# A change to a kernel

A Trainium2 kernel in Tile for eight cores. Each change is traced through the code before it is run; then its result is given, and at the end why.

## The inputs

From the reference program:

~~~python
kernel_name = 'mk_seq_postln_d1_jaxref_r4_702da6'
_drawn_inputs = setup_float32
def setup_float32(seed: int=0):
    np.random.seed(seed)
    _w = jnp.asarray
    def _L0_attn_setup():
        import jax, jax.numpy as jnp
        import numpy as np
        B, T, D = (4, 512, 256)
        def ste_sign(x):
            return jax.lax.stop_gradient(jnp.sign(x) - x) + x
        key = jax.random.key(0)
        kx, kq, kk, kv = jax.random.split(key, 4)
        return {'x': jax.random.normal(kx, (B, T, D), dtype=jnp.float32), 'bv_q': jax.random.normal(kq, (D,), dtype=jnp.float32) * 0.02, 'bv_k': jax.random.normal(kk, (D,), dtype=jnp.float32) * 0.02, 'bv_v': jax.random.normal(kv, (D,), dtype=jnp.float32) * 0.02}
    _L0_attn_in = _L0_attn_setup()
    def _L0_ffn_setup():
        import math
        import jax, jax.numpy as jnp
        import numpy as np
        CAPACITY_FACTOR = 1.25
        key = jax.random.key(0)
        ks = jax.random.split(key, 5)
        B, S, H, F, E = (4, 1024, 256, 256, 32)
        scale_in = 1.0 / math.sqrt(H)
        scale_mid = 1.0 / math.sqrt(F)
        return {'x': jax.random.normal(ks[0], (B, S, H), dtype=jnp.float32), 'w_router': jax.random.normal(ks[1], (H, E), dtype=jnp.float32) * scale_in, 'w_gate': jax.random.normal(ks[2], (E, H, F), dtype=jnp.float32) * scale_in, 'w_up': jax.random.normal(ks[3], (E, H, F), dtype=jnp.float32) * scale_in, 'w_down': jax.random.normal(ks[4], (E, F, H), dtype=jnp.float32) * scale_mid}
    _L0_ffn_in = _L0_ffn_setup()
    _d = {'L0_attn_x': _L0_attn_in['x'], 'L0_attn_bv_q': _L0_attn_in['bv_q'], 'L0_attn_bv_k': _L0_attn_in['bv_k'], 'L0_attn_bv_v': _L0_attn_in['bv_v'], 'L0_ffn_w_router': _L0_ffn_in['w_router'], 'L0_ffn_w_gate': _L0_ffn_in['w_gate'], 'L0_ffn_w_up': _L0_ffn_in['w_up'], 'L0_ffn_w_down': _L0_ffn_in['w_down']}
    _x0 = _d['L0_attn_x']
    _d['L0_attn_x'] = jax.random.normal(jax.random.fold_in(jax.random.key(0), 1), (4, 2048, 256), dtype=_x0.dtype)
    del _x0
    return _d
def setup_float32(seed=0):
    import zlib
    import numpy as np
    out = dict(_drawn_inputs(seed))
    spreads = {}
    factors = {}
    for name, (base, spread) in spreads.items():
        noise = np.random.default_rng([zlib.crc32(name.encode()), seed]).standard_normal(out[name].shape)
        drawn = base * np.exp(spread * noise) if base else spread * noise
        out[name] = jnp.asarray(drawn.astype(out[name].dtype))
    for name, factor in factors.items():
        out[name] = (out[name] * factor).astype(out[name].dtype)
    return out
def setup_inputs():
    return {k: jnp.asarray(v).astype(jnp.bfloat16) for k, v in setup_float32(0).items()}
~~~

## The kernel

This version passes the check below.

~~~python
from concourse import mybir
from concourse.libnrt import PhysicalAddress, get_dma_mask_from_physical, logical_to_physical_core_id
import concourse.bass as bass
G = [list(range(8))]
BF = mybir.dt.bfloat16
F16 = mybir.dt.float16
F32 = mybir.dt.float32
I32 = mybir.dt.int32
U32 = mybir.dt.uint32
ALU = mybir.AluOpType
AF = mybir.ActivationFunctionType
ET = mybir.EngineType
AX = mybir.AxisListType
EPS = 1e-5
MAGIC = 1.5 * 2.0**23
TINY = 2.0**-126
W = 52
NX = 9
NS = 512
NG = 2
ARMS = 512
CAP = 320.0
def input_shard_spec():
    return {"L0_attn_x": (("core_a", "core_b"), None, None)}
def kernel(tc, ins, outs):
    nc = tc.nc
    out = outs[0]
    x = ins["L0_attn_x"]
    bvq, bvk, bvv = ins["L0_attn_bv_q"], ins["L0_attn_bv_k"], ins["L0_attn_bv_v"]
    wr_d = ins["L0_ffn_w_router"]
    with (
        tc.sbuf_pool(name="keep", bufs=1) as keep,
        tc.psum_pool(name="ps", bufs=1) as ps,
    ):
        def bank_y(shape, dt, name):
            return ps.tile(shape, dt, name=name, tag="y", bufs=4)
        def bank_s(shape, dt, name):
            return ps.tile(shape, dt, name=name, tag="s", bufs=3)
        def bank_m(shape, dt, name):
            return ps.tile(shape, dt, name=name, tag="m", bufs=1)
        def kt(shape, dt, name):
            return keep.tile(shape, dt, name=name)
        wts = kt([128, 3, 32, 2, 256], BF, "wts")
        hb = kt([128, 8, 256], BF, "hb")
        logit = kt([128, 8, 32], F32, "logit")
        og = kt([128, 8, 2, 32], BF, "og")
        mx = kt([128, 8, 8], F32, "mx")
        mi = kt([128, 8, 8], U32, "mi")
        pk = kt([128, 40], F32, "pk")
        gpk = kt([128, 8, 40], F32, "gpk")
        slot = kt([128, 8], F32, "slot")
        ident = kt([128, 128], BF, "ident")
        identf = kt([16, 16], F32, "identf")
        ones = kt([128, 128], BF, "ones")
        ustr = kt([128, 128], BF, "ustr")
        usib = kt([128, 128], BF, "usib")
        dif = kt([128, 128], F32, "dif")
        maskb = kt([128, 192], BF, "maskb")
        iot8 = kt([128, 8], F32, "iot8")
        iotp = kt([128, 8], F32, "iotp")
        iot8h = kt([128, 8], F32, "iot8h")
        iote = kt([128, 32], F32, "iote")
        ioteu = kt([128, 32], U32, "ioteu")
        pidc = kt([128, 1], F32, "pidc")
        pc = kt([128, 1], F32, "pc")
        bc = kt([128, 1], F32, "bc")
        wcol = kt([128, 1], F32, "wcol")
        wc2 = kt([128, 1], F32, "wc2")
        sp = kt([128, 4], F32, "sp")
        io16 = kt([128, NS], F16, "io16")
        bef = kt([128, 8], F32, "bef")
        same = kt([128, 8], F32, "same")
        odd = kt([128, 8], F32, "odd")
        rsa = kt([128, 8], F32, "rsa")
        nba = kt([128, 8], F32, "nba")
        zero32 = kt([128, 32], F32, "zero32")
        wr = kt([128, 2, 32], BF, "wr")
        cq = kt([128, 2], F32, "cq")
        bvec = kt([128, 2, 2], BF, "bvec")
        early_cm = tc.sbuf_pool(name="early", bufs=1)
        early = early_cm.__enter__()
        xs = early.tile([128, 16, 256], BF, name="xs")
        vv = early.tile([128, 16, 256], BF, name="vv")
        st = early.tile([128, 2, 2048], BF, name="st")
        qt = early.tile([128, 2, 1024], BF, name="qt")
        mval = early.tile([128, 192], F32, name="mval")
        bvb = early.tile([128, 256], BF, name="bvb")
        xq = early.tile([128, 8, 256], BF, name="xq")
        man = tc.manual_schedule(engines={ET.PE, ET.Activation, ET.DVE, ET.Pool})
        man.__enter__()
        nc.scalar.dma_start(out=bvec[:, 0], in_=bvq[:].rearrange("(h p) -> p h", p=128))
        nc.scalar.dma_start(out=bvec[:, 1], in_=bvk[:].rearrange("(h p) -> p h", p=128))
        nc.gpsimd.dma_start(out=bvb[:], in_=bvv[:].rearrange("(o d) -> o d", o=1).to_broadcast([128, 256]))
        nc.vector.memset(ones[:], 1.0)
        warm = kt([128, 1], F32, "warm")
        nc.vector.memset(warm[:], 0.0)
        epsc = kt([128, 1], F32, "epsc")
        nc.vector.memset(epsc[:], EPS / 4)
        nc.sync.dma_start(out=wr[:], in_=wr_d[:].rearrange("(h p) e -> p h e", p=128))
        nc.scalar.activation(warm[:], warm[:], AF.Sigmoid)
        nc.gpsimd.iota(dif[:], pattern=[[1, 128]], base=0, channel_multiplier=-1, allow_small_or_imprecise_dtypes=True)
        nc.vector.tensor_scalar(ident[:], dif[:], 0.0, None, op0=ALU.is_equal)
        def load_x(c):
            nc.sync.dma_start(
                out=xs[:, 4 * c : 4 * c + 4],
                in_=x[0, 512 * c : 512 * c + 512].rearrange("(k p) d -> p k d", p=128),
            )
        for c in range(4):
            load_x(c)
        apar = nc.scalar.partition_id() & 1
        for c in range(2):
            nc.scalar.dma_start(
                out=xq[:, 4 * c : 4 * c + 4],
                in_=x[0].rearrange("(j a two) d -> two a j d", two=2, a=128)[bass.ds(apar, 1)].rearrange("o a j d -> (o a) j d")[:, 4 * c : 4 * c + 4],
            )
        for e4 in range(8):
            for m, nm in enumerate(("L0_ffn_w_gate", "L0_ffn_w_up", "L0_ffn_w_down")):
                nc.sync.dma_start(
                    out=wts[:, m, 4 * e4 : 4 * e4 + 4],
                    in_=ins[nm][4 * e4 : 4 * e4 + 4].rearrange("e (c p) f -> p e c f", p=128),
                )
        wu = bank_m([128, 128], F32, "wu")
        for _ in range(36):
            nc.tensor.matmul(wu[:], ones[:], ones[:], start=True, stop=True)
        ppid = nc.gpsimd.partition_id()
        vpar = nc.vector.partition_id() & 1
        def iota(t, pattern, mult, base=0):
            nc.gpsimd.iota(t, pattern=pattern, base=base, channel_multiplier=mult, allow_small_or_imprecise_dtypes=True)
        def sign_inplace(o, i, eng=nc.vector):
            eng.tensor_scalar(o, i, -TINY, TINY, op0=ALU.max, op1=ALU.min)
            eng.tensor_scalar(o, o, 1.0 / TINY, None, op0=ALU.mult)
        sgs, tps = {}, {}
        def prep_sign(c):
            sgs[c] = early.tile([128, 4, 256], BF, name="sg", bufs=2)
            sign_inplace(sgs[c][:], xs[:, 4 * c : 4 * c + 4])
        def prep_tr(c):
            tps[c] = [bank_s([128, 4, 128], BF, "tp") for _ in range(2)]
            for h in range(2):
                for k in range(4):
                    nc.tensor.transpose(tps[c][h][:, k], sgs[c][:, k, 128 * h : 128 * h + 128], ident[:])
                o = st[:, h, 512 * c : 512 * c + 512]
                i = tps[c][h][:].rearrange("p k t -> p (k t)")
                if h == 0:
                    nc.scalar.copy(o, i)
                else:
                    nc.vector.tensor_copy(o, i)
        def prep_q(c, h):
            o = qt[:, h, 256 * c : 256 * c + 256]
            par = apar if h == 0 and c < 2 else vpar
            i = st[:, h, 512 * c : 512 * c + 512].rearrange("p (i two) -> p two i", two=2)[:, bass.ds(par, 1)].rearrange("p o i -> p (o i)")
            if h == 0 and c < 2:
                nc.scalar.activation(o, i, AF.Copy, scale=cq[:, h : h + 1])
            else:
                nc.vector.tensor_scalar(o, i, cq[:, h : h + 1], None, op0=ALU.mult)
        def prep_v(c):
            for k in range(4):
                nc.gpsimd.tensor_tensor(vv[:, 4 * c + k], xs[:, 4 * c + k], bvb[:], op=ALU.mult)
        iota(iot8[:], [[1, 8]], 0)
        iota(iotp[:], [[0, 4], [1, 2]], 0)
        iota(mval[:], [[2, 192]], -1, base=-128)
        nc.gpsimd.tensor_copy(pidc[:], iot8[:, bass.ds(ppid, 1)])
        nc.gpsimd.tensor_copy(pc[:], iotp[:, bass.ds(ppid, 1)])
        nc.gpsimd.tensor_scalar(mval[:], mval[:], pc[:], 0.0, op0=ALU.add, op1=ALU.is_lt)
        nc.gpsimd.tensor_scalar(maskb[:], mval[:], -30000.0, None, op0=ALU.mult)
        sign_inplace(bvb[:], bvb[:], nc.gpsimd)
        nc.vector.memset(zero32[:], 0.0)
        nc.vector.tensor_scalar(ustr[:], dif[:], 0.0, None, op0=ALU.is_gt)
        nc.vector.tensor_scalar(identf[:], dif[0:16, 0:16], 0.0, None, op0=ALU.is_equal)
        prep_sign(0)
        prep_sign(1)
        sign_inplace(bvec[:], bvec[:])
        nc.vector.tensor_tensor(cq[:], bvec[:, 0], bvec[:, 1], op=ALU.mult)
        prep_tr(0)
        prep_q(0, 1)
        prep_tr(1)
        prep_q(0, 0)
        prep_q(1, 0)
        prep_q(1, 1)
        prep_v(0)
        prep_v(1)
        def consts():
            iota(iote[:], [[1, 32]], 0)
            iota(ioteu[:], [[1, 32]], 0)
            iota(wcol[:], [[1, 1]], 1)
            iota(sp[:], [[128, 4]], 1)
            iota(iot8h[:], [[1, 4], [0, 2]], 0)
            iota(io16[:], [[1, NS]], 0)
            for _ in range(11):
                yield
            nc.vector.tensor_scalar(wc2[:], wcol[:], -float(W), -float(W + NS), op0=ALU.mult, op1=ALU.add)
            nc.vector.tensor_scalar(bc[:], pidc[:], pc[:], 0.5, op0=ALU.subtract, op1=ALU.mult)
            nc.vector.tensor_scalar(usib[:], dif[:], pc[:], 0.0, op0=ALU.add, op1=ALU.is_gt)
            nc.vector.tensor_scalar(bef[:], iot8h[:], bc[:], None, op0=ALU.is_lt)
            nc.vector.tensor_scalar(same[:], iot8h[:], bc[:], None, op0=ALU.is_equal)
            nc.vector.tensor_scalar(odd[:], iot8[:], pidc[:], None, op0=ALU.not_equal)
            nc.vector.tensor_tensor(same[:], same[:], odd[:], op=ALU.mult)
        def rstd(mv, n, eps, y, nb):
            eng = nc.gpsimd
            v = keep.tile([128, n], F32, name=f"rv{n}", bufs=2)
            t = keep.tile([128, n], F32, name=f"rt{n}", bufs=2)
            nm = keep.tile([128, n], F32, name=f"rm{n}", bufs=2)
            eng.tensor_scalar(v[:], mv[:, :, 1], eps, None, op0=ALU.add)
            eng.tensor_scalar(nm[:], mv[:, :, 0], -1.0, None, op0=ALU.mult)
            eng.tensor_scalar(y.bitcast(I32), v[:].bitcast(I32), -0.5, 1597463007.0, op0=ALU.mult, op1=ALU.add)
            eng.tensor_scalar(v[:], v[:], -0.5, None, op0=ALU.mult)
            for _ in range(2):
                eng.tensor_tensor(t[:], y, y, op=ALU.mult)
                eng.tensor_tensor(t[:], t[:], v[:], op=ALU.mult)
                eng.tensor_scalar(t[:], t[:], 1.5, None, op0=ALU.add)
                eng.tensor_tensor(y, t[:], y, op=ALU.mult)
            eng.tensor_tensor(nb, nm[:], y, op=ALU.mult)
        def stats(src, mv):
            stt = keep.tile([128, 6], F32, name="bst", bufs=4)
            nc.vector.bn_stats(stt[:], src)
            nc.vector.bn_aggr(mv, stt[:])
        yts = {}
        mvs = {}
        ats = {}
        def qk(g, kb):
            base = 4 * g
            j0 = max(kb // 2, base)
            diag = kb // 2 >= base
            at = early.tile([128, 512], BF, name="at", bufs=4)
            n = 128 * (base + 4 - j0)
            q0 = 128 * j0
            sc = bank_s([128, 512], F32, "sc")
            for h in range(2):
                nc.tensor.matmul(
                    sc[:, 0:n], st[:, h, 128 * kb : 128 * kb + 128], qt[:, h, q0 : q0 + n],
                    start=h == 0, stop=(h == 1 and not diag),
                )
            if diag:
                m0 = 64 if kb % 2 == 0 else 0
                nc.tensor.matmul(sc[:, 0:128], ident[:], maskb[:, m0 : m0 + 128], start=False, stop=True)
            nc.scalar.activation(at[:, 0:n], sc[:, 0:n], AF.Sigmoid, scale=0.25)
            ats[g, kb] = at
        def av(g, kb):
            base = 4 * g
            j0 = max(kb // 2, base)
            if kb == 0:
                yts[g] = [bank_y([128, 2, 256], F32, "yacc") for _ in range(2)]
                mvs[g] = keep.tile([128, 4, 2], F32, name="mv1", bufs=2)
            yt, at = yts[g], ats[g, kb]
            for j in range(j0, base + 4):
                y = yt[(j - base) // 2]
                nc.tensor.matmul(
                    y[:, j % 2], at[:, 128 * (j - j0) : 128 * (j - j0) + 128], vv[:, kb],
                    start=kb == 0 and j % 2 == 0, stop=False, skip_group_check=True,
                )
                if kb == 2 * j + 1:
                    nc.tensor.matmul(y[:, j % 2], ident[:], xq[:, j], start=False, stop=True, skip_group_check=True)
            if kb % 4 == 3 and kb // 2 > base:
                stt = [keep.tile([128, 6], F32, name="bst", bufs=4) for _ in range(2)]
                for jj in range(2):
                    nc.vector.bn_stats(stt[jj][:], yt[(kb // 2 - base) // 2][:, jj])
                for jj in range(2):
                    nc.vector.bn_aggr(mvs[g][:, kb // 2 - base - 1 + jj], stt[jj][:])
        ga = kt([128, 8], F32, "ga")
        gate_ = [None]
        pjl = {}
        dl_ = []
        nos, ois, exs, xts, pts, yTs = {}, {}, {}, {}, {}, {}
        hts = {}
        def normal(g, pr):
            yt, mv = yts[g], mvs[g]
            c = slice(4 * g + 2 * pr, 4 * g + 2 * pr + 2)
            rstd(mv[:, 2 * pr : 2 * pr + 2], 2, EPS, rsa[:, c], nba[:, c])
            for _ in range({(0, 0): 12, (0, 1): 9, (1, 0): 8, (1, 1): 6}[g, pr]):
                yield
            for jj in range(2):
                j = 4 * g + 2 * pr + jj
                if g:
                    if jj:
                        yield
                        yield
                    nc.scalar.activation(hb[:, j], yt[pr][:, jj], AF.Identity, scale=rsa[:, j : j + 1], bias=nba[:, j : j + 1])
                else:
                    nc.vector.tensor_scalar(hb[:, j], yt[pr][:, jj], rsa[:, j : j + 1], nba[:, j : j + 1], op0=ALU.mult, op1=ALU.add)
            yield
        def center(g, pr):
            yt, mv = yts[g], mvs[g]
            if pr == 0:
                hts[g] = keep.tile([128, 4, 2, 128], BF, name="ht", bufs=1)
            ht = hts[g]
            ce = keep.tile([128, 2, 256], BF, name="ce", bufs=2)
            if g and pr:
                yield
            for jj in range(2):
                nc.vector.tensor_scalar(ce[:, jj], yt[pr][:, jj], mv[:, 2 * pr + jj, 0:1], None, op0=ALU.subtract)
                if g and pr and jj == 0:
                    yield
            for _ in range(3 if g and pr else 4):
                yield
            tpb = bank_m([128, 2, 2, 128], BF, "tpb")
            for jj in range(2):
                for h in range(2):
                    nc.tensor.transpose(tpb[:, jj, h], ce[:, jj, 128 * h : 128 * h + 128], ident[:])
            nc.vector.tensor_copy(ht[:, 2 * pr : 2 * pr + 2], tpb[:])
            yield
        def route(g):
            base = 4 * g
            js = slice(base, base + 4)
            ht = hts[g]
            for _ in range(1 + g):
                yield
            lg = bank_m([128, 4, 32], F32, "lg")
            for jj in range(4):
                for h in range(2):
                    nc.tensor.matmul(lg[:, jj], ht[:, jj, h], wr[:, h], start=h == 0, stop=h == 1)
            nc.vector.tensor_copy(logit[:, js], lg[:])
            yield
            for j in range(base, base + 4):
                nc.vector.max(mx[:, j], logit[:, j])
            if g:
                yield
            for j in range(base, base + 4):
                nc.vector.max_index(mi[:, j], mx[:, j], logit[:, j])
            if g:
                yield
            ib = ioteu[:].rearrange("p (o e) -> p o e", o=1).to_broadcast([128, 4, 32])
            mb = mi[:, js, 0:1].to_broadcast([128, 4, 32])
            nc.vector.tensor_tensor(og[:, js, 0], ib, mb, op=ALU.is_equal)
            nc.vector.tensor_tensor(og[:, js, 1], ib, mb, op=ALU.is_gt)
            yield
            yield
            rk = bank_m([128, 5, 2, 32], F32, "rk")
            for jj in range(4):
                j = base + jj
                nc.tensor.matmul(rk[:, 4], ones[:], og[:, j], start=jj == 0, stop=jj == 3, skip_group_check=True)
                nc.tensor.matmul(
                    rk[:, 0:4, 0], ones[:], og[:, j : j + 1, 1].to_broadcast([128, 4, 32]), start=False, stop=False, skip_group_check=True
                )
                if jj < 3:
                    nc.tensor.matmul(
                        rk[:, jj + 1 : 4, 0], ones[:], og[:, j : j + 1, 0].to_broadcast([128, 3 - jj, 32]), start=False, stop=False,
                        skip_group_check=True,
                    )
            nc.tensor.matmul(rk[:, 0:4, 0], ustr[:], og[:, js, 0], start=False, stop=True, skip_group_check=True)
            prod = keep.tile([128, 4, 32], F32, name="prod", bufs=2)
            nc.vector.tensor_tensor(prod[:], rk[:, 0:4, 0], og[:, js, 0], op=ALU.mult)
            nos[g] = no = keep.tile([128, 2, 32], F32, name=f"no{g}")
            nc.vector.tensor_copy(no[:], rk[:, 4])
            nc.vector.tensor_reduce(slot[:, js], prod[:], axis=AX.X, op=ALU.add)
            ois[g] = oi = keep.tile([1, 32], I32, name=f"oi{g}")
            nc.vector.tensor_copy(oi[:], no[0:1, 1])
            yield
        def dispatch(g):
            base = 4 * g
            xt = keep.tile([128, 2, NS + W], BF, name=f"xt{g}", tag="xy", bufs=3)
            nc.gpsimd.memset(xt[:, :, NS:], 0.0)
            pjs = []
            for jj in range(4):
                pj = keep.tile([128, NS], BF, name="pj", bufs=8)
                nc.vector.tensor_scalar(pj[:], io16[:], slot[:, base + jj : base + jj + 1], None, op0=ALU.is_equal)
                pjs.append(pj)
                if jj % 2:
                    yield
            if g:
                dl_.append(1)
                yield
                yield
            pjl[g] = pjs
            xp = [bank_y([128, 512], F32, "xp") for _ in range(2)]
            for jj in range(4):
                for h in range(2):
                    nc.tensor.matmul(xp[h][:], hb[:, base + jj, 128 * h : 128 * h + 128], pjs[jj][:], start=jj == 0, stop=jj == 3)
            nc.vector.tensor_copy(xt[:, 0, 0:NS], xp[0][:])
            if g:
                yield
            nc.scalar.copy(xt[:, 1, 0:NS], xp[1][:])
            xts[g] = xt
            yield
        def extras(g):
            no = nos[g]
            def col(name):
                return keep.tile([128, 32], F32, name=name, bufs=2)
            cnt, off = no[:, 0], no[:, 1]
            t0, nx, ei, ee, s0, s1, vvv = (col(n) for n in ("t0", "nx", "ei", "ee", "s0", "s1", "vvv"))
            es = keep.tile([128, 2], F32, name="es", bufs=2)
            nc.vector.tensor_scalar(t0[:], cnt, 1.0 / W, -(W + 1.0) / (2.0 * W), op0=ALU.mult, op1=ALU.add)
            nc.vector.tensor_scalar(t0[:], t0[:], MAGIC, None, op0=ALU.add)
            yield
            nc.vector.tensor_scalar(nx[:], t0[:], MAGIC, 0.0, op0=ALU.subtract, op1=ALU.max)
            nc.vector.tensor_tensor_scan(ei[:], nx[:], zero32[:], 0.0, op0=ALU.add, op1=ALU.add)
            yield
            nc.vector.tensor_tensor(ee[:], ei[:], nx[:], op=ALU.subtract)
            nc.vector.tensor_scalar(s0[:], ee[:], wcol[:], None, op0=ALU.is_le)
            yield
            nc.vector.scalar_tensor_tensor(s1[:], ei[:], wcol[:], s0[:], op0=ALU.is_gt, op1=ALU.mult)
            nc.vector.scalar_tensor_tensor(t0[:], s1[:], 1.0, iote[:], op0=ALU.mult, op1=ALU.mult, accum_out=es[:, 0:1])
            yield
            nc.vector.tensor_tensor(vvv[:], cnt, off, op=ALU.add)
            nc.vector.scalar_tensor_tensor(vvv[:], ee[:], float(W), vvv[:], op0=ALU.mult, op1=ALU.add)
            yield
            nc.vector.scalar_tensor_tensor(t0[:], vvv[:], wc2[:], s1[:], op0=ALU.add, op1=ALU.mult, accum_out=es[:, 1:2])
            nc.vector.tensor_scalar(es[:, 1:2], es[:, 1:2], float(NS), None, op0=ALU.add)
            for _ in range(6 if g else 4):
                yield
            exp_ = bank_m([1, 2, 16], F32, "exp")
            for q in range(2):
                nc.tensor.matmul(exp_[:, q], es[0:16, q : q + 1], identf[:], start=True, stop=True)
            ex = keep.tile([1, 2, 16], I32, name=f"ex{g}")
            nc.vector.tensor_copy(ex[:], exp_[:])
            exs[g] = ex
        def unsort_prep(g):
            base = 4 * g
            js = slice(base, base + 4)
            hl = keep.tile([128, 2, 4], BF, name="hl", bufs=2)
            nc.vector.tensor_copy(hl[:, 0], slot[:, js])
            nc.vector.tensor_tensor(hl[:, 1], slot[:, js], hl[:, 0], op=ALU.subtract)
            yield
            yield
            srow = keep.tile([128, NS], F16, name="srow", bufs=1)
            sr = (bank_m if g else bank_s)([128, 4, 128], F32, "sr")
            for k in range(4):
                for q in range(2):
                    nc.tensor.matmul(
                        sr[:, k], hl[:, q, k : k + 1].to_broadcast([128, 128]), ident[:], start=q == 0, stop=q == 1
                    )
            nc.scalar.copy(srow[:], sr[:].rearrange("p a b -> p (a b)"))
            pt = late.tile([128, 4, NS], BF, name=f"pt{g}")
            for k in range(4):
                if g:
                    yield
                (nc.vector if g else nc.gpsimd).tensor_scalar(pt[:, k], srow[:], sp[:, k : k + 1], None, op0=ALU.is_equal)
            pts[g] = pt
        why = "window starts are prefix sums of token counts, at most 512; experts are at most 31"
        def gate_up(xt, pair):
            m = len(pair)
            gp = bank_s([128, 2, 4, W], F32, "gp")
            for s, (w, o) in enumerate(pair):
                for k in range(2):
                    for f in range(4):
                        nc.tensor.matmul(
                            gp[:, s, f], w[:, f // 2, k, (f % 2) * 128 : (f % 2) * 128 + 128],
                            xt[:, k, bass.ds(o, W)], start=k == 0 and f == 0 and s == 0, stop=k == 1 and f == 3 and s == m - 1,
                            skip_group_check=True,
                        )
            sl = keep.tile([128, 2, 2, W], BF, name="sl", bufs=3)
            hm = keep.tile([128, 2, 2, W], BF, name="hm", bufs=4)
            nc.scalar.activation(sl[:, 0:m], gp[:, 0:m, 0:2], AF.Silu)
            nc.vector.tensor_tensor(hm[:, 0:m], sl[:, 0:m], gp[:, 0:m, 2:4], op=ALU.mult)
            return hm
        def down(g, yT, pair, hm):
            yp = bank_y([128, 2, 2, W], F32, "yp")
            for s, (w, o) in enumerate(pair):
                for hh in range(2):
                    for k in range(2):
                        nc.tensor.matmul(
                            yp[:, s, hh], w[:, 2, k, 128 * hh : 128 * hh + 128], hm[:, s, k],
                            start=k == 0, stop=k == 1,
                        )
            for s, (w, o) in enumerate(pair):
                if g and turn[0] % 2:
                    nc.vector.tensor_copy(yT[:, :, bass.ds(o, W)], yp[:, s])
                else:
                    nc.scalar.copy(yT[:, :, bass.ds(o, W)], yp[:, s])
            turn[0] += 1
        turn = [0]
        pend = []
        def drain():
            g, p, hm = pend.pop(0)
            down(g, yTs[g], p, hm)
        def ffn(g):
            xt, oi = xts[g], ois[g]
            yTs[g] = yT = keep.tile([128, 2, NS + W], BF, name=f"yT{g}", tag="xy", bufs=3)
            fetched = []
            def step(pair, lag=3):
                pend.append((g, pair, gate_up(xt, pair)))
                while len(pend) > lag:
                    drain()
            ws = [keep.tile([128, 3, 2, 256], BF, name="wx", bufs=NX) for _ in range(NX)]
            def fetch():
                es_ = nc.values_load_multi_w_load_instructions(
                    exs[g][0:1, 0, 0:NX], engines=[ET.SP], min_val=0, max_val=31, skip_runtime_bounds_check_because=why
                )[1]
                for i in range(NX):
                    for m, nm in enumerate(("L0_ffn_w_gate", "L0_ffn_w_up", "L0_ffn_w_down")):
                        nc.sync.dma_start(
                            out=ws[i][:, m], in_=ins[nm][bass.ds(es_[i], 1)].rearrange("o (c p) f -> p (o c) f", p=128)
                        )
            for grp in range(4):
                _, os_ = nc.values_load_multi_w_load_instructions(
                    oi[0:1, 8 * grp : 8 * grp + 8], engines=[ET.PE, ET.Activation] + [ET.DVE] * g, min_val=0, max_val=NS,
                    skip_runtime_bounds_check_because=why,
                )
                for q in range(4):
                    step([(wts[:, :, 8 * grp + 2 * q + i], os_[2 * q + i]) for i in range(2)])
                    if g in exs and not fetched:
                        fetched.append(1)
                        fetch()
                    yield
            assert fetched
            _, os_ = nc.values_load_multi_w_load_instructions(
                exs[g][0:1, 1, 0:NX], engines=[ET.PE, ET.Activation] + [ET.DVE] * g, min_val=0, max_val=NS,
                skip_runtime_bounds_check_because=why,
            )
            if g == 0:
                while 1 not in xts:
                    yield
            for q in range((NX + 1) // 2):
                step([(ws[i], os_[i]) for i in range(2 * q, min(NX, 2 * q + 2))], (3, 3, 2, 2, 1)[q] if g else 3)
                yield
            while g and pend:
                drain()
            if g:
                ffn_done.append(1)
        def gates():
            dl = late.tile([128, 8, 32], F32, name="dl")
            nc.gpsimd.tensor_tensor(dl[:], logit[:], mx[:, :, 0:1].to_broadcast([128, 8, 32]), op=ALU.subtract)
            nc.gpsimd.tensor_tensor(dl[:], dl[:], rsa[:].rearrange("p (j o) -> p j o", o=1).to_broadcast([128, 8, 32]), op=ALU.mult)
            while not dl_:
                yield
            nc.scalar.activation(dl[:], dl[:], AF.Exp)
            nc.scalar.activation(warm[:], warm[:], AF.Silu)
            for _ in range(3):
                yield
            zs = late.tile([128, 8], F32, name="zs")
            gate = late.tile([128, 8], F32, name="gate")
            nc.vector.tensor_reduce(zs[:], dl[:], axis=AX.X, op=ALU.add)
            nc.vector.reciprocal(gate[:], zs[:])
            nc.vector.tensor_scalar(gate[:], gate[:], 0.5, None, op0=ALU.mult)
            gate_[0] = gate
            yield
        def exchange():
            nc.vector.tensor_tensor(pk[:, 8:40], nos[0][:, 0], nos[1][:, 0], op=ALU.add)
            nc.vector.tensor_copy(pk[:, 0:8], mi[:, :, 0])
            with tc.collective(replica_groups=G, shared_outs=[gpk[:]], sems=1) as cc:
                (r1,) = cc.sems
                inc = cc.remote_dma_broadcast_einops(gpk[:], pk[:], remote_sem=r1, repeat="R p f -> S p R f")
                cc.wait_inc(r1, inc, acquire=[gpk[:]])
        ohs_ = []
        def others():
            tb = late.tile([128, 32, 8], F32, name="tb", tag="tb")
            cb = late.tile([128, 32], F32, name="cb")
            ts_ = late.tile([128, 8, 8], F32, name="ts")
            sidx = late.tile([128, 8, 1], F32, name="sidx")
            ohs = late.tile([128, 8, 32], BF, name="ohs")
            nc.gpsimd.tensor_tensor(
                ts_[:], gpk[:, :, 0:8].rearrange("p r j -> p j r"), same[:].rearrange("p (o r) -> p o r", o=1).to_broadcast([128, 8, 8]), op=ALU.mult
            )
            nc.gpsimd.tensor_tensor(
                tb[:], gpk[:, :, 8:40].rearrange("p r e -> p e r"), bef[:].rearrange("p (o r) -> p o r", o=1).to_broadcast([128, 32, 8]), op=ALU.mult
            )
            for _ in range(2):
                yield
            nc.vector.tensor_reduce(sidx[:, :, 0], ts_[:], axis=AX.X, op=ALU.add)
            yield
            nc.vector.tensor_tensor(
                ohs[:], iote[:].rearrange("p (o e) -> p o e", o=1).to_broadcast([128, 8, 32]), sidx[:].to_broadcast([128, 8, 32]), op=ALU.is_equal
            )
            yield
            nc.vector.tensor_reduce(cb[:], tb[:], axis=AX.X, op=ALU.add)
            ohs_.extend((ohs, cb))
            yield
        def capacity():
            while len(ohs_) < 2:
                yield
            ohs, cb = ohs_
            yield
            yield
            r2 = bank_s([128, 8, 32], F32, "r2")
            nc.tensor.matmul(r2[:], ustr[:], og[:, :, 0], start=True, stop=False, skip_group_check=True)
            nc.tensor.matmul(r2[:], usib[:], ohs[:], start=False, stop=False, skip_group_check=True)
            for j in range(7):
                for q, o_ in enumerate((og[:, j : j + 1, 0], ohs[:, j : j + 1])):
                    nc.tensor.matmul(
                        r2[:, j + 1 :], ones[:], o_.to_broadcast([128, 7 - j, 32]), start=False, stop=(j == 6 and q == 1),
                        skip_group_check=True,
                    )
            pr8 = late.tile([128, 8, 32], F32, name="pr8", tag="tb")
            nc.vector.tensor_tensor(
                pr8[:], r2[:], cb[:].rearrange("p (o e) -> p o e", o=1).to_broadcast([128, 8, 32]), op=ALU.add
            )
            yield
            nc.vector.tensor_tensor(pr8[:], pr8[:], og[:, :, 0], op=ALU.mult)
            yield
            pos = late.tile([128, 8], F32, name="pos")
            nc.vector.tensor_reduce(pos[:], pr8[:], axis=AX.X, op=ALU.add)
            yield
            while gate_[0] is None:
                yield
            gate = gate_[0]
            nc.vector.scalar_tensor_tensor(ga[:], pos[:], CAP, gate[:], op0=ALU.is_lt, op1=ALU.mult)
            gates_done.append(1)
            yield from gate_slots(0)
            yield from gate_slots(1)
        gates_done = []
        gss = {}
        def gate_slots(g):
            pjs = pjl[g]
            js = slice(4 * g, 4 * g + 4)
            gh = late.tile([128, 2, 4], BF, name="gh", bufs=2)
            nc.vector.tensor_copy(gh[:, 0], ga[:, js])
            nc.vector.tensor_tensor(gh[:, 1], ga[:, js], gh[:, 0], op=ALU.subtract)
            yield
            yield
            gp_ = bank_m([128, 4, 2], F32, "gs")
            for k in range(4):
                for t in range(4):
                    nc.tensor.matmul(gp_[:, k], pjs[t][:, 128 * k : 128 * k + 128], gh[:, :, t], start=t == 0, stop=t == 3)
            gs = late.tile([128, 4], F32, name="gs", bufs=2)
            nc.vector.tensor_reduce(gs[:], gp_[:], axis=AX.X, op=ALU.add)
            gss[g] = gs
            yield
        def finish(g):
            base = 4 * g
            while g not in pts or g not in gss or (g and not ffn_done) or any(p[0] == g for p in pend):
                yield
            yT, pt, gs = yTs[g], pts[g], gss[g]
            ys = late.tile([128, 4, 256], BF, name="ys", bufs=1)
            for h2 in range(2):
                tq = bank_m([128, 2, 2, 128], BF, "tq") if h2 == 0 else bank_s([128, 2, 2, 128], BF, "tq")
                for k in range(2):
                    for h in range(2):
                        nc.tensor.transpose(tq[:, k, h], yT[:, h, 128 * (2 * h2 + k) : 128 * (2 * h2 + k) + 128], ident[:])
                for k in range(2):
                    kk = 2 * h2 + k
                    o, i, a = ys[:, kk], tq[:, k].rearrange("p h t -> p (h t)"), gs[:, kk : kk + 1]
                    if h2 == 0:
                        nc.vector.tensor_scalar(o, i, a, None, op0=ALU.mult)
                    else:
                        nc.scalar.activation(o, i, AF.Copy, scale=a)
            if g:
                nc.scalar.activation(warm[:], warm[:], AF.Sqrt)
                wu = bank_s([128, 128], F32, "wu2")
                for _ in range(10):
                    nc.tensor.matmul(wu[:], ones[:], ones[:], start=True, stop=True)
            yield
            yield
            mv = late.tile([128, 4, 2], F32, name="mv2", bufs=2)
            rs = late.tile([128, 4], F32, name="rs2", bufs=2)
            nb = late.tile([128, 4], F32, name="nb2", bufs=2)
            fin = [keep.tile([128, 2, 256], BF, name=f"fin{g}{pr}") for pr in range(2)]
            def back(zp, t):
                nc.tensor.matmul(zp, ident[:], hb[:, base + t], start=True, stop=False)
                for k in range(4):
                    nc.tensor.matmul(zp, pt[:, k, 128 * t : 128 * t + 128], ys[:, k], start=False, stop=k == 3)
            def stat2(pr, src):
                stt = [keep.tile([128, 6], F32, name="bst", bufs=4) for _ in range(2)]
                for i in range(2):
                    nc.vector.bn_stats(stt[i][:], src[i])
                for i in range(2):
                    nc.vector.bn_aggr(mv[:, 2 * pr + i], stt[i][:])
            if g == 0:
                zk = keep.tile([128, 2, 256], F32, name="zk", tag="ht", bufs=1)
                zs = []
                for pr in range(2):
                    while pr and not (1 in exs and 1 in pts and 1 in gss):
                        yield
                    zb = bank_m([128, 2, 256], F32, "zp")
                    for i in range(2):
                        back(zb[:, i], 2 * pr + i)
                    if pr == 0:
                        nc.scalar.copy(zk[:], zb[:])
                        zb = zk
                    zs += [zb[:, i] for i in range(2)]
                    yield
                    if pr:
                        stat2(0, zs)
                        yield
                        stat2(1, zs[2:])
                rstd(mv, 4, EPS / 4, rs[:], nb[:])
                for _ in range(6):
                    yield
                for t in range(4):
                    nc.scalar.activation(fin[t // 2][:, t % 2], zs[t], AF.Identity, scale=rs[:, t : t + 1], bias=nb[:, t : t + 1])
                    if t % 2:
                        send(t // 2, fin[t // 2])
                        yield
                return
            for pr in range(2):
                c = slice(2 * pr, 2 * pr + 2)
                zs = [bank_y([128, 256], F32, "zp")[:] for _ in range(2)]
                for i in range(2):
                    back(zs[i], 2 * pr + i)
                stat2(pr, zs)
                nc.scalar.activation(rs[:, c], mv[:, c, 1], AF.Sqrt, bias=epsc[:])
                nc.vector.reciprocal(rs[:, c], rs[:, c])
                nc.vector.scalar_tensor_tensor(nb[:, c], mv[:, c, 0], -1.0, rs[:, c], op0=ALU.mult, op1=ALU.mult)
                for i in range(2):
                    t = 2 * pr + i
                    if i:
                        nc.vector.tensor_scalar(fin[pr][:, i], zs[i], rs[:, t : t + 1], nb[:, t : t + 1], op0=ALU.mult, op1=ALU.add)
                    else:
                        nc.scalar.activation(fin[pr][:, i], zs[i], AF.Identity, scale=rs[:, t : t + 1], bias=nb[:, t : t + 1])
                send(2 + pr, fin[pr])
        ffn_done = []
        ags = []
        def send(pc_, fin):
            ag = ags[pc_]
            for arm in tc.SwitchCoreId([ET.Pool], n=ARMS):
                rank, root = arm.logical % 8, arm.logical - arm.logical % 8
                phys = [logical_to_physical_core_id(root + r, arm.node_id_4, trn_type="TRN2") for r in range(8)]
                assert phys[rank] == arm.pa.phys
                if rank == 0:
                    if pc_ == 0:
                        cc.wait_entry_barrier(synchronizes=[a[:] for a in ags])
                    n = sum(bin(get_dma_mask_from_physical(p, phys[0])).count("1") for p in phys[1:])
                    cc.wait_inc(cc.sems[pc_], n, acquire=[ag[:]])
                else:
                    to = PhysicalAddress.from_phys(phys[0])
                    cc.remote_dma(
                        ag[:, rank - 1], fin[:], remote_sem=cc.sems[pc_], pid=to.pnc, routing_id=arm.pa.rid,
                        dma_engine_mask=get_dma_mask_from_physical(phys[rank], phys[0]),
                    )
            for r in range(8):
                nc.sync.dma_start(
                    out=out[r // 2, 512 * pc_ : 512 * pc_ + 512].rearrange("(j a two) d -> two a j d", two=2, a=128)[r % 2],
                    in_=ag[:, r - 1] if r else fin[:],
                )
        def chain(*gens):
            for gen in gens:
                yield from gen
        def call(f, *a):
            f(*a)
            yield
        items = [(0, kb) for kb in range(8)] + [(1, kb) for kb in range(16)]
        later = {1: (prep_sign, 2), 2: (prep_tr, 2), 3: (prep_sign, 3), 4: (prep_tr, 3)}
        def both(*gens):
            gens = list(gens)
            while gens:
                for gen in list(gens):
                    if next(gen, gens) is gens:
                        gens.remove(gen)
                yield
        def after(n, gen):
            for _ in range(n):
                yield
            yield from gen
        active = []
        def advance():
            for gen in list(active):
                if next(gen, active) is active:
                    active.remove(gen)
        for n in range(len(items) + 2):
            if n < len(items):
                qk(*items[n])
            if n >= 2:
                av(*items[n - 2])
                g, kb = items[n - 2]
                if kb == 8 * g + 3:
                    active.append(center(g, 0))
                    active.append(normal(g, 0))
                if kb == 8 * g + 7:
                    active.append(normal(g, 1))
                    if g == 0:
                        active.append(chain(center(0, 1), route(0), both(dispatch(0), extras(0))))
            if n in later:
                f, c = later[n]
                f(c)
                if f is prep_tr:
                    prep_v(c)
                    prep_q(c, 0)
                    prep_q(c, 1)
            if n == 5:
                active.append(consts())
            if n < len(items) + 1:
                advance()
        nc.scalar.activation(warm[:], warm[:], AF.Silu)
        active.append(chain(center(1, 1), route(1), both(gates(), chain(call(exchange), after(2, others())), after(1, dispatch(1)), after(1, extras(1)))))
        early_cm.__exit__(None, None, None)
        late_cm = tc.sbuf_pool(name="late", bufs=1)
        late = late_cm.__enter__()
        for i in range(4):
            ag = late.tile([128, 7, 2, 256], BF, name=f"ag{i}")
            ags.append(ag)
        active.append(capacity())
        active.append(after(3, unsort_prep(0)))
        advance()
        while 0 not in xts:
            advance()
        for n, _ in enumerate(ffn(0)):
            advance()
            if 18 <= n < 22:
                nc.gpsimd.memset(ags[n - 18][:].bitcast(F32), 0.0)
        while 1 not in xts:
            advance()
        ccm = tc.collective(replica_groups=G, shared_outs=[a[:] for a in ags], sems=4)
        cc = ccm.__enter__()
        active.append(chain(finish(0), finish(1)))
        active.append(after(2, unsort_prep(1)))
        for _ in ffn(1):
            advance()
        while active:
            advance()
        ccm.__exit__(None, None, None)
        man.__exit__(None, None, None)
        late_cm.__exit__(None, None, None)
~~~

## The check

Each version is built for the chip and then run in the instruction-level simulator with its race detector on. The run must end, and the outputs must be finite and agree with the reference within bounds. A version can fail by a data race, a semaphore race, a deadlock, NaN or inf, wrong values, a read of memory that it has not written, or a refusal by the build. The simulator fills memory that was never written with NaN and refuses most reads of bytes that still belong to an earlier tile. Tile gives a tile its slot at its first write; tiles of one tag take their slots in the order in which the code first writes them, while other ready work may be reordered; a deadlock over slots is found when the kernel is built. The race detector takes semaphore waits and drains, with what follows from them, as order. Queue order serves between TensorE's matmuls and transposes, except in the row-tile case below; on another engine it does not order a compute instruction's write after an earlier compute instruction's read, whatever the distance. It also counts as data races, when nothing orders them, two engines on one PSUM bank and 32-partition quadrant, reads included; two matmuls from different row tiles of one tiling mode into one bank and quadrant; and two Pool instructions in which different Q7 cores both read or both write the same 16 partitions, the cores being counted from each operand's start partition. A wait on an engine's compute instruction covers its earlier compute instructions. Most reads of SBUF or PSUM bytes last written under another tensor's name are refused, padding included.

## Change 1, to the kernel above

~~~diff
--- before.py
+++ after.py
@@ -16,6 +16,7 @@
 TINY = 2.0**-126
 W = 52
 NX = 9
+NX0 = 4
 NS = 512
 NG = 2
 ARMS = 512
@@ -401,6 +402,7 @@
                 nc.tensor.matmul(exp_[:, q], es[0:16, q : q + 1], identf[:], start=True, stop=True)
             ex = keep.tile([1, 2, 16], I32, name=f"ex{g}")
             nc.vector.tensor_copy(ex[:], exp_[:])
+            nc.vector.tensor_scalar(ex[:, 0, 15:16], ei[0:1, 31:32], float(NX0), None, op0=ALU.is_gt)
             exs[g] = ex
         def unsort_prep(g):
             base = 4 * g
@@ -474,11 +476,20 @@
                 es_ = nc.values_load_multi_w_load_instructions(
                     exs[g][0:1, 0, 0:NX], engines=[ET.SP], min_val=0, max_val=31, skip_runtime_bounds_check_because=why
                 )[1]
-                for i in range(NX):
+                def load(i):
                     for m, nm in enumerate(("L0_ffn_w_gate", "L0_ffn_w_up", "L0_ffn_w_down")):
                         nc.sync.dma_start(
                             out=ws[i][:, m], in_=ins[nm][bass.ds(es_[i], 1)].rearrange("o (c p) f -> p (o c) f", p=128)
                         )
+                for i in range(NX0):
+                    load(i)
+                more = nc.values_load_multi_w_load_instructions(
+                    exs[g][0:1, 0, 15:16], engines=[ET.SP], min_val=0, max_val=1, skip_runtime_bounds_check_because=why
+                )[1][0]
+                for arm in tc.Switch({ET.SP: more}, 2):
+                    if arm:
+                        for i in range(NX0, NX):
+                            load(i)
             for grp in range(4):
                 _, os_ = nc.values_load_multi_w_load_instructions(
                     oi[0:1, 8 * grp : 8 * grp + 8], engines=[ET.PE, ET.Activation] + [ET.DVE] * g, min_val=0, max_val=NS,
@@ -498,9 +509,18 @@
             if g == 0:
                 while 1 not in xts:
                     yield
-            for q in range((NX + 1) // 2):
-                step([(ws[i], os_[i]) for i in range(2 * q, min(NX, 2 * q + 2))], (3, 3, 2, 2, 1)[q] if g else 3)
-                yield
+            for q in range(NX0 // 2):
+                step([(ws[i], os_[i]) for i in range(2 * q, 2 * q + 2)], 3 - g * q)
+                yield
+            more = nc.values_load_multi_w_load_instructions(
+                exs[g][0:1, 0, 15:16], engines=[ET.PE, ET.Activation, ET.DVE], min_val=0, max_val=1,
+                skip_runtime_bounds_check_because=why,
+            )[1][0]
+            for arm in tc.Switch({e: more for e in (ET.PE, ET.Activation, ET.DVE)}, 2):
+                if arm:
+                    for i in range(NX0, NX, 2):
+                        pair = [(ws[k], os_[k]) for k in range(i, min(NX, i + 2))]
+                        down(g, yT, pair, gate_up(xt, pair))
             while g and pend:
                 drain()
             if g:
~~~

### Trace

1. Hunks in order.
 (a) `NX0 = 4` is a new constant.
 (b) `extras` adds a DVE `tensor_scalar` from `ei[0:1, 31:32]` into `ex[:, 0, 15:16]`.
 (c) `fetch` loads `ws[0..3]` always, and `ws[4..8]` in a `tc.Switch` on SP steered by that word.
 (d) The extra windows become two `step` calls with a yield each. A `tc.Switch` on PE, Activation and DVE then runs windows 4..8 through `down(..., gate_up(...))` with no yield and no `pend`. Tags touched: `s`, `y`, `sl`, `hm`, `wx`, `xy`. The yields of `ffn` fall from five to two in its tail.

2. Flag operand. `ei` is fp32 in SBUF, written by `tensor_tensor_scan` in the same `extras`; with `bufs=2` and two groups, neither tile is displaced. `ex` is [1, 2, 16] I32, so the output is [1, 1] and so is the input, both starting at partition 0. `is_gt` gives 0 or 1, converted to int32, within `max_val=1`. It follows `nc.vector.tensor_copy(ex[:], exp_[:])`, so it replaces column 15; window loads read only `0:NX`, columns 0..8. `ei` comes from `no`, an all-ones matmul result, so partition 0 holds the true totals. Tile orders both the overwrite and the loads.

3. Does the flag mean what the arms assume? `ei[31]` is the inclusive sum of `nx`, the number of extra windows. With 4 or fewer, indices 0..3 hold them all. For an unused index `s1` is zero, so `es[:, 1]` is NS = 512 and the window writes `yT` columns 512..563. `finish` reads only columns 0..511. Skipping those windows loses nothing. With 5 or more, arm 1 does them all, up to 9 as before.

4. SP and the compute engines load the same word of `exs[g]`, so they agree. When arm 0 runs, `ws[4..8]` is neither loaded nor read. When arm 1 runs, `load(i)` for 4..8 fills all three matrices of each. How Tile balances the DMA counts when an arm is skipped lies in the builder; the printed lines do not show it, and Tile generates all semaphores.

5. Order of `yT` writes. For g = 0, 16 base steps at lag 3 leave b13, b14, b15. After q = 0 `pend` is b14, b15, e0; after q = 1 it is b15, e0, e1. The switch then writes windows 4..8 before b15 is drained. Could b15 (experts 30 and 31) spoil them? An extra starts at `off + cnt - W*(k+1)`, so it is aligned to its expert's end and stays inside that expert. If expert 30 has an extra, its count exceeds 52 and its base window stays inside it. If not, base 30 may spill into 31, but base 31 follows in the same pair and covers `off31..off31+51`, which contains the spill. Other experts end before `off30`. Values come out the same. For g = 1 the lags are 3 and 2, so `pend` is e0, e1; these write regions disjoint from windows 4..8, bar column 512 on.

6. Slots of `hm`, `bufs=4`. At the g = 0 switch b15, e0, e1 hold three. Pair (4,5) takes the fourth, its `down` reads it at once, and (6,7) and (8) need a slot again. Would that require b15's slot, freed only after the switch? Slots come from a pool of free ones, so the fourth, released by the matmuls of `down`, serves each pair. `sl` (3) and `gp` on tag `s` (3) are consumed inside `gate_up`; `yp` (4) inside `down`. No tile in `s` or `y` at that point waits on a reader written after the switch: `xp` of group 1 was copied before `xts[1]` was set.

7. Slots of `wx`, 9. `pend` still owns reads of `ws[0..3]` after ffn(0). In ffn(1), steps 1, 2 and 3 drain b15, e0 and e1. `exs[1]` is set at chain call 27 (next step), so group 1's fetch comes later and its slots have readers already written. No cycle.

8. Yields lost: does `nc.gpsimd.memset(ags[n - 18]...)` for 18 <= n < 22 still reach all four? Every core's output DMAs read `ag[:, r - 1]`, and ranks other than 0 get nothing written there except the memset, so one missing yield would leave bytes unwritten. Count calls of the second chain; the lone `advance()` is call 1, yield n of ffn(0) gives call n + 2.
 `center(1, 1)`: calls 1, 2, then 3 to 5, transposes at 6. `route(1)`: 7, 8, `lg` at 9, max 10, index 11, `og` 12, idle 13, `rk` 14. `both` starts at 15, where `after(1, ...)` yields. `dispatch(1)`: 16, 17, `dl_` at 18, idle 19, `xp` and first copy at 20, `xts[1]` at 21.

9. The first loop `while 0 not in xts` must add no calls. Chain 0 enters at n = 9: `center(0,1)` takes 5 calls, `route(0)` calls 6 to 10, `dispatch(0)` 11 and 12, `xts[0]` at 13, which is n = 21 of the main loop. So it adds none. In ffn(0) the 16 base yields are n = 0..15, calls 2..17. The wait yields at n = 16, 17, 18, 19, calls 18..21, and call 21 sets `xts[1]`. Two tail yields give n = 20 and 21. The memsets at 18, 19, 20, 21 all happen, with none to spare.

10. `exs[0]`: `extras(0)` begins at chain call 11, has 9 yields, and sets it at call 20, which is ffn(0) n = 2. `fetched` is set by the next step, so the assert holds. For g = 1 `extras(1)` begins at 16, has 11 yields and sets `exs[1]` at 27; ffn(0) ends at call 23, so ffn(1) reaches 27 at its fourth yield.

11. Fewer advances before ffn(1): `finish(0)` still guards on `pts`, `gss`, `pend`, and for its held `zp` bank on `exs`, `pts`, `gss` of group 1, users of tag `m`. `finish(1)` waits for `ffn_done`, appended after the drains. `while active` runs whatever is left.

12. Registers: `os_` for g = 0 is on PE and Activation only. In the switch `down` at g = 0 copies on ScalarE, so DVE needs no window offset; at g = 1 DVE has `os_`. `turn` alternates at build time, consistent with that.

13. No fault follows from the printed lines. The riskiest access is the output DMA's read of `ag` on ranks other than 0, closed by `while 1 not in xts` giving four yields so that n reaches 21. Remaining doubt is the builder's handling of skipped arms, and slot reuse for `hm` inside the switch. The forecast is a pass.

Verdict before the run: it passes the check (chance of passing: 75 in 100).

### Result

The version deadlocked.

~~~text
concourse.bass_interp.DeadlockException: Deadlock detected!
Tile hm_1651 (needed by I-1632, BassTileSwitchBlock from kernel.py::519) is waiting for a slot of tag 'hm' (without tag= or offset=, a tile's tag is its name) of pool 'keep' (bufs=4); only 3 of that tag's slots are held (by hm_1482, hm_1573, hm_1612), but this control-flow block can't start until as many are free as its body uses.
If the tiles on a line above must be live at the same time, raise bufs= for their tag or give some of them another tag.
Core 0, ins I-1736, InstTensorLoad from kernel.py::494 deadlocked waiting for instruction I-1632, BassTileSwitchBlock from kernel.py::519 to start in instruction I-1736
Core 0, ins I-1737, InstTensorLoad from kernel.py::494 deadlocked waiting for instruction I-1632, BassTileSwitchBlock from kernel.py::519 to start in instruction I-1737
Core 0, ins I-1748, InstMatmult from kernel.py::436 deadlocked waiting for instruction I-1736, InstTensorLoad from kernel.py::494 to start in instruction I-1748
Core 0, ins I-1748, InstMatmult from kernel.py::436 deadlocked waiting for instruction I-1738, InstTensorLoad from kernel.py::494 to start in instruction I-1748
Core 0, ins I-1748, InstMatmult from kernel.py::436 deadlocked waiting for instruction I-1698, InstMatmult from kernel.py::436 to start in instruction I-1748
Core 0, ins I-1749, InstMatmult from kernel.py::436 deadlocked waiting for instruction I-1748, InstMatmult from kernel.py::436 to start in instruction I-1749
Core 0, ins I-1749, InstMatmult from kernel.py::436 deadlocked waiting for instruct
~~~

## Trying a fix

Step 6 saw b15, e0 and e1 holding three `hm` slots but let one free slot serve all pairs. The message contradicts that reuse: three of four are held (`hm_1482`, `hm_1573`, `hm_1612`), and the `tc.Switch` block I-1632 cannot start until as many are free as its body uses. The body calls `gate_up` for (4,5), (6,7) and (8), so three `hm` tiles against one free slot. The holders' readers are the `down` calls still in `pend`, written after the block, and PE, Activation and DVE keep code order. The later loads I-1736 and I-1737 therefore wait too. At g = 1 e0 and e1 leave only two free. A repair can write those readers before the block. Draining `pend` there cures both groups and needs no more SBUF. `sl` and `gp` fit with exactly three slots each, `yp` with four.

~~~diff
--- before.py
+++ after.py
@@ -513,4 +513,6 @@
                 step([(ws[i], os_[i]) for i in range(2 * q, 2 * q + 2)], 3 - g * q)
                 yield
+            while pend:
+                drain()
             more = nc.values_load_multi_w_load_instructions(
                 exs[g][0:1, 0, 15:16], engines=[ET.PE, ET.Activation, ET.DVE], min_val=0, max_val=1,
@@ -522,6 +524,4 @@
                         pair = [(ws[k], os_[k]) for k in range(i, min(NX, i + 2))]
                         down(g, yT, pair, gate_up(xt, pair))
-            while g and pend:
-                drain()
             if g:
                 ffn_done.append(1)
~~~

With `pend` empty, all four `hm` slots can be free for the three in the body. Yields do not change, so the memsets still reach n = 21. `finish(0)` may start up to three steps earlier, but its held `zp` bank still waits for group 1. The remaining risk is that `sl` and tag `s` need every one of their three slots free, and that the builder meets tiles written in one switch and read in another. A pass is more likely. Chance of passing: 72 in 100.

The patched version passed the check.

The run confirms that the patch cures the deadlock (the patched version was not run on a chip). It gives up carrying b15, e0 and e1 past the switch. No run tests whether a smaller drain would do. "`finish(0)` may start up to three steps earlier" is wrong. The drain clears its guard on `pend` two calls earlier, at call 24 in place of 26, but `gss[0]` is set only at call 29, so its start does not move.

## Why change 1 failed

The deciding rule is the message's: where its body uses no more tiles of a tag than there are slots, a control-flow block starts only when as many of those slots are free as its body first writes tiles of that tag. The slots are asked for at entry, so where the engines keep code order a tile whose reader is written after the block counts as held for all of it. Before change 1 `ffn` had no such block: each `step` took one `hm` slot and then drained to its lag, so at most three tiles stayed pending and the next `gate_up` found the fourth.

On a chip. The build stops while the instructions are being ordered, so no program exists and nothing reaches a chip.

The trace in hindsight. Step 6 asked the right question and closed it wrongly: "Slots come from a pool of free ones, so the fourth, released by the matmuls of `down`, serves each pair." It treated the arm as straight-line code that takes slots one tile at a time, without checking how a control-flow block acquires them. Its own count was right. Three pairs in the arm against a single free slot, with the readers of the held tiles placed after the block, was the warning.

Step 6 looked only at group 0. By step 5's lags group 1 enters with two held and two free, again too few if the body takes one slot for each of its three pairs; the failing build stopped before showing that, and the patched version drains both groups.

Step 13 left `hm` reuse inside the switch as a doubt, yet ranked the `ag` read as the riskiest access. The counts in steps 8 to 10 hold on recount, and the patched version keeps those yields.

To carry over. When code that writes tiles moves into a control-flow block such as a `tc.Switch`, compare, for each tag, the number of tiles the whole body first writes with the slots free at entry, counting as held, where the engines keep code order, every tile already written whose reader comes after the block.
